# Skipping the per-tile bias loads of the routed experts when a parity slot keeps its expert (SP weight and bias loading)

A Trainium2 kernel in raw Bass, reviewed for correctness before it was run.

## The reference

~~~python
import numpy as np
import jax
import jax.numpy as jnp
def _softmax(x, axis=-1):
    return jax.nn.softmax(x, axis=axis)
def _gelu(x):
    return jax.nn.gelu(x, approximate=True)
def _silu(x):
    return jax.nn.silu(x)
def _sigmoid(x):
    return jax.nn.sigmoid(x)
def _layernorm(x, axis=-1, eps=1e-05):
    m = jnp.mean(x, axis=axis, keepdims=True)
    v = jnp.var(x, axis=axis, keepdims=True)
    return (x - m) / jnp.sqrt(v + eps)
def _scatter_add(tgt, idx, src, axis=0):
    return tgt.at[idx].add(src)
def _segment_sum(src, seg, n):
    return jax.ops.segment_sum(src, seg, n)
kernel_name = 'mk_prb_d1_jaxref_r4_463ead'
def setup_inputs(seed: int=0):
    np.random.seed(seed)
    _w = jnp.asarray
    def _L0_attn_setup():
        import jax, jax.numpy as jnp
        import numpy as np
        B, S, D, DV = (1, 1024, 256, 256)
        key = jax.random.key(seed)
        kq, kk, kv, ks, kp = jax.random.split(key, 5)
        return {'q': jax.random.normal(kq, (B, S, D), dtype=jnp.float32), 'k': jax.random.normal(kk, (B, S, D), dtype=jnp.float32), 'v': jax.random.normal(kv, (B, S, DV), dtype=jnp.float32), 'scale_factor': jax.random.normal(ks, (1,), dtype=jnp.float32), 'dropout_p': jax.random.uniform(kp, (1,), dtype=jnp.float32)}
    _L0_attn_in = _L0_attn_setup()
    def _L0_ffn_setup():
        import jax, jax.numpy as jnp
        import numpy as np
        import math
        N_EMBD = 256
        HIDDEN = 4 * N_EMBD
        N_EXPERTS = 8
        TOP_K = 2
        B, T = (4, 512)
        def new_gelu(x):
            c = math.sqrt(2.0 / math.pi)
            return 0.5 * x * (1.0 + jnp.tanh(c * (x + 0.044715 * x * x * x)))
        def _moe_forward(x, Wfc_s, bfc_s, Wproj_s, bproj_s, Wr, Wfc, bfc, Wproj, bproj):
            Bb, Tt, C = x.shape
            xf = x.reshape(Bb * Tt, C)
            N = Bb * Tt
            shared = new_gelu(xf @ Wfc_s + bfc_s) @ Wproj_s + bproj_s
            logits = xf @ Wr
            probs = jax.nn.softmax(logits, axis=-1)
            topk_p, topk_i = jax.lax.top_k(probs, TOP_K)
            topk_p = topk_p / jnp.sum(topk_p, axis=-1, keepdims=True)
            gate = jnp.zeros((N, N_EXPERTS), dtype=xf.dtype)
            gate = gate.at[jnp.arange(N)[:, None], topk_i].add(topk_p)
            routed = jnp.zeros_like(xf)
            for e in range(N_EXPERTS):
                h = new_gelu(xf @ Wfc[e] + bfc[e]) @ Wproj[e] + bproj[e]
                routed = routed + h * gate[:, e:e + 1]
            return (shared + routed).reshape(Bb, Tt, C)
        key = jax.random.key(seed)
        ks = jax.random.split(key, 10)
        s = 0.02
        return {'x': jax.random.normal(ks[0], (B, T, N_EMBD), dtype=jnp.float32), 'Wfc_s': jax.random.normal(ks[1], (N_EMBD, HIDDEN), dtype=jnp.float32) * s, 'bfc_s': jnp.zeros((HIDDEN,), dtype=jnp.float32), 'Wproj_s': jax.random.normal(ks[2], (HIDDEN, N_EMBD), dtype=jnp.float32) * s, 'bproj_s': jnp.zeros((N_EMBD,), dtype=jnp.float32), 'Wr': jax.random.normal(ks[3], (N_EMBD, N_EXPERTS), dtype=jnp.float32) * s, 'Wfc': jax.random.normal(ks[4], (N_EXPERTS, N_EMBD, HIDDEN), dtype=jnp.float32) * s, 'bfc': jnp.zeros((N_EXPERTS, HIDDEN), dtype=jnp.float32), 'Wproj': jax.random.normal(ks[5], (N_EXPERTS, HIDDEN, N_EMBD), dtype=jnp.float32) * s, 'bproj': jnp.zeros((N_EXPERTS, N_EMBD), dtype=jnp.float32)}
    _L0_ffn_in = _L0_ffn_setup()
    _d = {'L0_attn_q': _L0_attn_in['q'], 'L0_attn_k': _L0_attn_in['k'], 'L0_attn_v': _L0_attn_in['v'], 'L0_attn_scale_factor': _L0_attn_in['scale_factor'], 'L0_attn_dropout_p': _L0_attn_in['dropout_p'], 'L0_ffn_Wfc_s': _L0_ffn_in['Wfc_s'], 'L0_ffn_bfc_s': _L0_ffn_in['bfc_s'], 'L0_ffn_Wproj_s': _L0_ffn_in['Wproj_s'], 'L0_ffn_bproj_s': _L0_ffn_in['bproj_s'], 'L0_ffn_Wr': _L0_ffn_in['Wr'], 'L0_ffn_Wfc': _L0_ffn_in['Wfc'], 'L0_ffn_bfc': _L0_ffn_in['bfc'], 'L0_ffn_Wproj': _L0_ffn_in['Wproj'], 'L0_ffn_bproj': _L0_ffn_in['bproj']}
    _x0 = _d['L0_attn_q']
    _d['L0_attn_q'] = jax.random.normal(jax.random.fold_in(jax.random.key(seed), 1), (8, 512, 256), dtype=_x0.dtype)
    del _x0
    return _d
def reference(L0_attn_q, L0_attn_k, L0_attn_v, L0_attn_scale_factor, L0_attn_dropout_p, L0_ffn_Wfc_s, L0_ffn_bfc_s, L0_ffn_Wproj_s, L0_ffn_bproj_s, L0_ffn_Wr, L0_ffn_Wfc, L0_ffn_bfc, L0_ffn_Wproj, L0_ffn_bproj):
    def _L0_attn_ref(q, k, v, scale_factor, dropout_p):
        import jax, jax.numpy as jnp
        import numpy as np
        B, S, D, DV = (1, 1024, 256, 256)
        b, s, d = q.shape
        step = s // 4
        scale = q[:, ::step].reshape(b, -1)
        qk = jnp.einsum('bsd,btd->bst', q, k)
        scaled_qk = qk * scale[:, None, :]
        softmax_qk = jax.nn.softmax(scaled_qk, axis=-1)
        return jnp.einsum('bst,btv->bsv', softmax_qk, v)
    def _L0_ffn_ref(x, Wfc_s, bfc_s, Wproj_s, bproj_s, Wr, Wfc, bfc, Wproj, bproj):
        import jax, jax.numpy as jnp
        import numpy as np
        import math
        N_EMBD = 256
        HIDDEN = 4 * N_EMBD
        N_EXPERTS = 8
        TOP_K = 2
        B, T = (4, 512)
        def new_gelu(x):
            c = math.sqrt(2.0 / math.pi)
            return 0.5 * x * (1.0 + jnp.tanh(c * (x + 0.044715 * x * x * x)))
        def _moe_forward(x, Wfc_s, bfc_s, Wproj_s, bproj_s, Wr, Wfc, bfc, Wproj, bproj):
            Bb, Tt, C = x.shape
            xf = x.reshape(Bb * Tt, C)
            N = Bb * Tt
            shared = new_gelu(xf @ Wfc_s + bfc_s) @ Wproj_s + bproj_s
            logits = xf @ Wr
            probs = jax.nn.softmax(logits, axis=-1)
            topk_p, topk_i = jax.lax.top_k(probs, TOP_K)
            topk_p = topk_p / jnp.sum(topk_p, axis=-1, keepdims=True)
            gate = jnp.zeros((N, N_EXPERTS), dtype=xf.dtype)
            gate = gate.at[jnp.arange(N)[:, None], topk_i].add(topk_p)
            routed = jnp.zeros_like(xf)
            for e in range(N_EXPERTS):
                h = new_gelu(xf @ Wfc[e] + bfc[e]) @ Wproj[e] + bproj[e]
                routed = routed + h * gate[:, e:e + 1]
            return (shared + routed).reshape(Bb, Tt, C)
        return _moe_forward(x, Wfc_s, bfc_s, Wproj_s, bproj_s, Wr, Wfc, bfc, Wproj, bproj)
    x = L0_attn_q
    xn = _layernorm(x, axis=-1)
    x = x + _L0_attn_ref(xn, L0_attn_k, L0_attn_v, L0_attn_scale_factor, L0_attn_dropout_p) + _L0_ffn_ref(xn, L0_ffn_Wfc_s, L0_ffn_bfc_s, L0_ffn_Wproj_s, L0_ffn_bproj_s, L0_ffn_Wr, L0_ffn_Wfc, L0_ffn_bfc, L0_ffn_Wproj, L0_ffn_bproj)
    return x
_drawn_inputs = setup_inputs
def setup_inputs(seed=0):
    import zlib
    import numpy as np
    out = dict(_drawn_inputs(seed))
    spreads = {'L0_ffn_bfc_s': (0.0, 0.305),
     'L0_ffn_bproj_s': (0.0, 0.1),
     'L0_ffn_bfc': (0.0, 0.444),
     'L0_ffn_bproj': (0.0, 0.1)}
    factors = {}
    for name, (base, spread) in spreads.items():
        noise = np.random.default_rng([zlib.crc32(name.encode()), seed]).standard_normal(out[name].shape)
        drawn = base * np.exp(spread * noise) if base else spread * noise
        out[name] = jnp.asarray(drawn.astype(out[name].dtype))
    for name, factor in factors.items():
        out[name] = (out[name] * factor).astype(out[name].dtype)
    return out
~~~

## The kernel before

This version passed the check below.

Parts that the change does not touch are left out, as marked.

~~~python
from contextlib import ExitStack, contextmanager
import concourse.bass as bass
from concourse import mybir
TOKENS, D = 4096, 256
BATCH, QLEN, KEYS = 8, 512, 1024
HID, EXPERTS, TOP = 1024, 8, 2
P = 128
TILE = 256
SUB = TILE // P
DC = D // P
HC = HID // P
BANKS = 4
SHARED = TOKENS // TILE
BLK_SHIFT = 7
BLOCKS = (TOKENS * TOP + EXPERTS * (P - 1)) // P
FULLS = (BLOCKS - EXPERTS) // 2
HALVES = BLOCKS - 2 * FULLS
ROUTED = FULLS + HALVES
MIXED = 2 * HALVES
CAP = TOKENS + P
SPARE = EXPERTS * CAP
QT = TOKENS // P
KC = KEYS // P
KH = KC // 2
WS = 256.0
EPS = 1e-5
ROW = 2 * D
ROWX = ROW + 4
QUADS = 4
QW = ROW // QUADS
NA = 8
R0 = NA
S3 = NA + ROUTED
GATHERS = 4
WARM = 31
X_LOADS = ((0, 1), (1, 1), (2, 2), (4, 4), (8, 4), (12, 4))
def is_half(j):
    return j < MIXED and j % 2 == 1
def moe_attention_block(nc, q, k, v, wfc_s, bfc_s, wproj_s, bproj_s, wr, wfc, bfc, wproj, bproj, out):
    f32, f16 = mybir.dt.float32, mybir.dt.float16
    i32, u32 = mybir.dt.int32, mybir.dt.uint32
    ALU = mybir.AluOpType
    ACT = mybir.ActivationFunctionType
    AX = mybir.AxisListType.X
    ds = bass.ds
    x_rows = q.rearrange("b s d -> (b s) d")
    out_rows = out.rearrange("b s d -> (b s) d")
# ... lines 48 to 53 left out
    def dram(name, shape, dt):
        return nc.dram_tensor(name, shape, dt, kind="Internal").ap()
    slots_x = dram("slots_x", (SPARE + TILE, ROWX), f16)
    tokens_y = dram("tokens_y", (TOP * TOKENS + TOP, D), f32)
    bias_e = dram("bias_e", (EXPERTS, D + 1), f32)
    key_scale = dram("key_scale", (SHARED, SUB * D), f32)
    wpack = dram("wpack", (EXPERTS * P, 4 * 2048), f16)
    k_pass = dram("k_pass", (KEYS, ROW), f16)
    bfct_d = dram("bfct_d", (P, EXPERTS * HC), f32)
    ctx = ExitStack()
    with ctx:
        def sb(name, shape, dt):
            return ctx.enter_context(nc.sbuf_tensor(name, shape, dt))
        def sem(name):
            return ctx.enter_context(nc.semaphore(name))
        def sem2(name):
            return [sem(name + "_even"), sem(name + "_odd")]
        def sb2(name, shape, dt):
            return [sb(name + str(n), shape, dt) for n in range(2)]
        ident_h = sb("ident_h", [P, P], f16)
        ident_f = sb("ident_f", [P, P], f32)
# ... lines 75 to 109 left out
        w_shared = sb2("w_shared", [P, 4096], f16)
        b_rows = sb("b_rows", [EXPERTS * HC + HC, P], f32)
        b_t = sb("b_t", [P, EXPERTS * HC + HC], f32)
        b_fc = sb2("b_fc", [P, HC], f32)
        b_pj = sb2("b_pj", [P, D + 1], f32)
        tail = sb2("tail", [P, SUB, 2], f32)
        to_i = sb2("to_i", [P, SUB], i32)
        b_pj_s = b_pj[0][0:EXPERTS, 0:D]
        b_both = sb("b_both", [EXPERTS, D + 1], f32)
        h32 = sb("h32", [P, HC, TILE], f32)
        h_split = sb2("h_split", [P, 2, HC, TILE], f16)
        cnt = sb("cnt", [P, EXPERTS], f32)
        cnt_i = sb("cnt_i", [P, EXPERTS], i32)
# ... lines 123 to 135 left out
        step_r = sb("step_r", [1, ROUTED], f32)
        tab_e = sb("tab_e", [1, ROUTED], i32)
        tab_x = sb("tab_x", [1, ROUTED], i32)
        tab_pad = sb("tab_pad", [1, EXPERTS], i32)
# ... lines 140 to 155 left out
        k_quad = [t[:, :].bitcast(f16).rearrange("p (t n) -> p t n", n=QW) for t in prob]
        w_fc = w_split
        w_pj = [t[:, :].bitcast(f16) for t in w_stage]
        k_split = [t[:, :, :, :].rearrange("p h c n -> p (h c n)").rearrange("p (c n) -> p c n", c=KH) for t in p_t]
        stages = [t[:, :] for t in w_stage] + [y_rows[:, :, :, :].rearrange("p g k d -> p (g k d)"),
# ... lines 161 to 163 left out
        ps_h = ctx.enter_context(nc.psum_tensor("ps_h", [P, BANKS * 512], f32))
        ps_v = ctx.enter_context(nc.psum_tensor("ps_v", [P, 1024], f32))
        ps_t = ctx.enter_context(nc.psum_tensor("ps_t", [P, 1024], f32))
# ... lines 167 to 171 left out
        def lg_ps(bank):
            return bank[:, 0:SUB * 2 * EXPERTS]
        def rk_ps(bank):
            return bank[:, 32:32 + SUB * EXPERTS]
        cn_ps = side[0][:, 48:48 + EXPERTS]
        bt_ps = misc[:, 128:128 + EXPERTS * HC + HC]
        s_const = sem("s_const")
        s_bias_in = sem("s_bias_in")
# ... lines 180 to 190 left out
        s_xs_in = sem2("s_xs_in")
        s_wfc_in = sem2("s_wfc_in")
        s_bfc_in = sem2("s_bfc_in")
        s_wpj_in = sem2("s_wpj_in")
        s_bpjx_in = sem2("s_bpjx_in")
        s_kv_in = sem2("s_kv_in")
        s_sc_in = sem2("s_sc_in")
# ... lines 198 to 225 left out
        s_row_tail = sem("s_row_tail")
        s_bias_e = sem("s_bias_e")
        s_wsc = sem("s_wsc")
        s_whi = sem("s_whi")
        s_wlo = sem("s_wlo")
        s_mm1 = sem("s_mm1")
        s_gelu = sem("s_gelu")
        s_hhi = sem("s_hhi")
        s_hlo = sem("s_hlo")
        s_mm2 = sem("s_mm2")
        s_ev = sem("s_ev")
        s_kv_hi = sem("s_kv_hi")
        s_kv_lo = sem("s_kv_lo")
# ... lines 239 to 256 left out
        LNA, RA, RB, TABLE = 5, 9, 6, 32
        CONSTS = 17
        PAD_ROWS, STEP_E = 2, TABLE - 7
        def chain(eng, s, start):
# ... lines 261 to 263 left out
            def link(ins, wait=False):
                ins.then_inc(s, 1)
                at[0] = at[0] + 1
                if wait:
                    settle()
            return link, settle
        def wait_ge(eng, s, value):
            eng.wait_ge(s, value)
            eng.nop(nofuse=True)
        @contextmanager
        def pairs(eng, first, end):
            with eng.Fori(0, (end - first) // 2) as m:
                yield eng.snap(m * 2 + first)
        def nth(n, par, each=16):
            return (n - par) * (each // 2) + each
        def rows(ap, first, n):
            return ap[ds(first, n), :].rearrange("(a p) d -> p a d", p=P)
        JOBS = 2 * EXPERTS
        SLOW = 10
        def scale_slot(n):
            return 2 * n if n < SLOW else 2 * SLOW + (n - SLOW) + (n - SLOW) // 3
        def hi_slot(n):
            return 2 * n + 1 if n < SLOW else scale_slot(n)
        def lo_slot(n, half):
            return 2 * n + 2 + half if n < SLOW else scale_slot(n) + 2
        LATE = list(range(NA * SUB, QT)) + list(range(NA * SUB))
        SUMS = (range(0, 5), range(5, 10), range(10, 15), range(15, 20), range(20, 24), range(24, 28), range(28, 32), ())
        def scattered(j, par, mixed):
            if mixed:
                return j * 24 + par * 8
            return j * 32 - 16 * HALVES
        def x_half(i, hl):
            return x_split[i % 3][:, :, 0:ROW].rearrange("p a (f h c) -> p h a f c", h=2, c=DC)[:, hl]
        def k_half(h, hl):
            return k_split[h].rearrange("p k (f h c) -> p h k f c", h=2, c=DC)[:, hl]
        def k_rowwise(h):
            return prob[h][:, :].rearrange("p (k c f) -> p k f c", k=KH, c=DC)
        def by_chunk(t):
            return t[:, :, :].rearrange("p a (c f) -> p a f c", c=DC)
        HH = HID // 2
        def half_cols(w, h, at=0):
            return w[:, at:at + DC * HID].rearrange("p (c n) -> p c n", c=DC)[:, :, h * HH:(h + 1) * HH]
        block = ctx.enter_context(nc.Block())
        @block.sync
        def _(sp):
# ... lines 309 to 312 left out
            def load_job(n):
# ... lines 314 to 320 left out
                elif n == 3:
                    wait_ge(sp, s_hlo, BANKS * NA)
                else:
                    wait_ge(sp, s_wlo, 2 * (n - 2))
                if n < EXPERTS:
                    src = wfc_rows[n * D:(n + 1) * D, :].rearrange("(c p) n -> p c n", p=P)
                else:
                    src = wproj_rows[(n - EXPERTS) * HID:(n - EXPERTS + 1) * HID, :].rearrange("(c p) n -> p c n", p=P)
                sp.dma_start(stages[n % 4].rearrange("p (c n) -> p c n", c=DC if n < EXPERTS else HC), src
                             ).then_inc(s_w_in[n % 4], 16)
            def store_job(n):
                wait_ge(sp, s_wlo, 2 * (n + 2))
                if n < EXPERTS:
                    dst = wpack[n * P:(n + 1) * P, 0:4096]
                else:
                    dst = wpack[(n - EXPERTS) * P:(n - EXPERTS + 1) * P, 4096:8192]
                sp.dma_start(dst, splits[n % 4]).then_inc(s_w_out[n % 4], 16)
            def store_row(i):
                par = i % 2
# ... lines 340 to 342 left out
            def load_scale(b):
# ... lines 344 to 347 left out
                src = key_scale[2 * b:2 * b + 2, :].rearrange("r n -> (r n)")
                sp.dma_start(scale_b[b % 2][:, :], src.partition_broadcast(P)).then_inc(s_sc_in[b % 2], 16)
            load_x(0)
            for h in range(2):
                sp.dma_start(half_cols(w_stage[0], h),
                             wfc_s[:, h * HH:(h + 1) * HH].rearrange("(c p) n -> p c n", p=P)).then_inc(s_w0_in[h], 16)
            sp.dma_start(wr32[:, :, :], wr.rearrange("(c p) e -> p c e", p=P)).then_inc(s_wr_in, 16)
            sp.dma_start(b_rows[0:EXPERTS * HC, :], bfc_rows).then_inc(s_bias_in, 16)
            sp.dma_start(b_rows[EXPERTS * HC:, :], bfc_s_rows).then_inc(s_bias_in, 16)
            load_x(1)
            sp.dma_start(w_stage[1][:, :].rearrange("p (c n) -> p c n", c=HC),
                         wproj_s.rearrange("(c p) n -> p c n", p=P)).then_inc(s_wproj_in, 16)
            sp.dma_start(b_pj_s[:, :], bproj_s.partition_broadcast(EXPERTS)).then_inc(s_bpj_in, 16)
            sp.dma_start(b_both[:, 0:D], bproj).then_inc(s_bpj_in, 16)
            load_x(2)
            wait_ge(sp, s_const, CONSTS)
            for a in range(SUB):
                sp.dma_start(rows(slots_x, SPARE + a * P, P), zeros[:, :, :]).then_inc(s_pad, 16)
            store_row(0)
            for n in range(2):
                sp.dma_start(prob[n][:, :].rearrange("p (c n) -> p c n", c=KH), rows(k_rows, n * KH * P, KH * P)
                             ).then_inc(s_kv_in[0], 16)
            load_job(0)
            wait_ge(sp, s_bt, 1)
            sp.dma_start(bfct_d, b_t[:, 0:EXPERTS * HC]).then_inc(s_bt_out, 16)
            wait_ge(sp, s_bias, 1)
            sp.dma_start(bias_e, b_both[:, :]).then_inc(s_bias_e, 16)
            load_x(3)
            store_row(1)
            for i in range(1, NA):
                if i == 1:
                    load_scale(0)
                if i == 2:
                    sp.dma_start(v_stage, rows(v_rows, 0, KEYS)).then_inc(s_kv_in[1], 16)
                if i == 3:
                    load_x(4)
                if i == 4:
                    load_scale(1)
                if i == 5:
                    load_x(5)
                if i in (3, 4):
                    h = i - 3
                    wait_ge(sp, s_kv_lo, h + 1)
                    sp.dma_start(rows(k_pass, h * KH * P, KH * P), k_split[h]).then_inc(s_k_out[h], 16)
                if i in (4, 5):
                    h = i - 4
                    wait_ge(sp, s_k_out[h], 16)
                    for qd in range(QUADS):
                        src = k_pass[h * KH * P:(h + 1) * KH * P, qd * QW:(qd + 1) * QW].rearrange("(b t) f -> t b f", t=32)
                        sp.dma_start(k_quad[h][qd * 32:(qd + 1) * 32, :, :], src).then_inc(s_k_in[h], 16)
                store_row(i + 1)
                if i == 1:
                    load_job(1)
                if i == 6:
                    load_job(2)
            held = [sp.alloc_register(f"held{n}") for n in range(2)]
            other = [sp.alloc_register(f"other{n}") for n in range(2)]
            row_at = [sp.alloc_register(f"row_at{n}") for n in range(2)]
            def expert_of(j):
                return sp.value_load(tab_e[0:1, ds(j, 1)], min_val=0, max_val=EXPERTS - 1)
            def load_weights(j_par, e, dst, first_col, loaded, always):
                def load():
                    sp.dma_start(dst[:, :], wpack[ds(e * P, P), first_col:first_col + 4096]).then_inc(loaded, 16)
                if always:
                    load()
                else:
                    with sp.If(sp.snap(other[j_par]) != 0):
                        load()
                    with sp.Else():
                        sp.sem_inc(loaded, 16)
            def load_fc(j, par, first=False):
                if not first:
                    wait_ge(sp, s_mm1, BANKS * (R0 + j - 1))
                e = expert_of(j)
                if not first:
                    sp.reg_alu(other[par], held[par], e, ALU.subtract)
                sp.reg_mov(held[par], e)
                load_weights(par, e, w_fc[par], 0, s_wfc_in[par], first)
                if not first:
                    wait_ge(sp, s_gelu, BANKS * (R0 + j - 1))
                sp.dma_start(b_fc[par][:, :], bfct_d[:, ds(e * HC, HC)]).then_inc(s_bfc_in[par], 16)
            def load_pj(j, par, first=False):
                if not first:
                    wait_ge(sp, s_mm2, 2 * (R0 + j - 1))
                e = sp.snap(held[par], min_val=0, max_val=EXPERTS - 1)
                load_weights(par, e, w_pj[par], 4096, s_wpj_in[par], first)
                if not first:
                    wait_ge(sp, s_ev, 2 * (R0 + j - 1))
                if first:
                    wait_ge(sp, s_bias_e, 16)
                sp.dma_start(b_pj[par][:, :], bias_e[ds(e, 1), :].rearrange("e n -> (e n)").partition_broadcast(P)
                             ).then_inc(s_bpjx_in[par], 16)
            def load_slots(j, par, half, first=False):
                if not first:
                    wait_ge(sp, s_xt2, j - 1)
                r = sp.value_load(tab_x[0:1, ds(j, 1)], min_val=0, max_val=SPARE)
                sp.reg_mov(row_at[par], r)
                n = P if half else TILE
                for qd in range(QUADS if first else QUADS // 2):
                    src = slots_x[ds(r, n), qd * QW:(qd + 1) * QW].rearrange("(b t) f -> t b f", t=32)
                    sp.dma_start(x_quad[par][qd * 32:(qd + 1) * 32, 0:n // 32, :], src).then_inc(s_xs_in[par], 16)
            def load_tail(j, par, half, first=False):
                if not first:
                    wait_ge(sp, s_to, j - 1)
                r = sp.snap(row_at[par], min_val=0, max_val=SPARE)
                subs = 1 if half else SUB
                sp.dma_start(tail[par][:, 0:subs, :].bitcast(f16),
                             slots_x[ds(r, subs * P), ROW:].rearrange("(a p) d -> p a d", p=P)).then_inc(s_tail[par], 16)
            for u in range(QT):
                k, phase = u // 3, u % 3
                i = NA + 1 + k
                if phase == 1 and i < SHARED:
                    store_row(i)
                if u == 0:
                    load_job(3)
                for n in range(JOBS):
                    if u == lo_slot(n, 1) + 1:
                        store_job(n)
                        if n + 4 < JOBS:
                            load_job(n + 4)
                if u % 4 == 2 and u // 4 + 2 < BATCH:
                    load_scale(u // 4 + 2)
                if u == 24:
                    wait_ge(sp, s_table, PAD_ROWS)
                    for e in range(EXPERTS):
                        first_pad = sp.value_load(tab_pad[0:1, e:e + 1], min_val=0, max_val=SPARE - P)
                        sp.dma_start(rows(slots_x, first_pad, P), zeros[:, :, :]).then_inc(s_pad, 16)
                if u == 27:
                    wait_ge(sp, s_table, TABLE)
                    wait_ge(sp, s_bt_out, 16)
                    for n in range(4):
                        wait_ge(sp, s_w_out[n], 16 * (EXPERTS // 4))
                    wait_ge(sp, s_w_out[0], 16 * (JOBS // 4))
                    load_fc(0, 0, first=True)
                    for par in range(2):
                        wait_ge(sp, s_scat[par], 32 * SHARED)
                    wait_ge(sp, s_pad, 16 * (EXPERTS + SUB))
# ... lines 485 to 493 left out
            def body2(j, par, slots=None, this=False):
                if j is not LAST:
                    load_fc(j + 1, 1 - par)
                load_tail(j, par, this, first=isinstance(j, int) and j == 1)
                if slots is not None:
                    load_slots(j + 2, par, *slots)
                load_pj(j, par, first=isinstance(j, int) and j == 1)
            LAST = ROUTED - 1
            body2(1, 1, slots=(is_half(3),), this=True)
            body2(2, 0, slots=(is_half(4),))
            with pairs(sp, 3, MIXED - 3) as j:
                body2(j, 1, slots=(True,), this=True)
                body2(j + 1, 0, slots=(False,))
            for j in range(MIXED - 3, MIXED + 2):
                body2(j, j % 2, slots=(is_half(j + 2),), this=is_half(j))
            with pairs(sp, MIXED + 2, ROUTED - 2) as j:
                body2(j, 0, slots=(False,))
                body2(j + 1, 1, slots=(False,))
# ... lines 512 to 525 left out
            for g in range(SHARED - NA):
# ... lines 527 to 532 left out
                for a in range(SUB):
                    u = (NA + g) * SUB + a
                    wait_ge(sp, s_gated, 2 * LATE.index(u) + 2)
                    wait_ge(sp, s_ev, 2 * (S3 + g) + a + 1)
                    store_out(u)
            wait_ge(sp, s_out, 16 * QT)
        @block.gpsimd
        def _(pool):
# ... lines 541 to 574 left out
            def split_w_lo(m, piece):
                src, dst = stages[(m - 2) % 4], splits[(m - 2) % 4]
                if piece == 0:
                    wait_ge(pool, s_whi, m)
                at = piece * 1024
                g.tensor_tensor(dst[:, 2048 + at:3072 + at], src[:, at:at + 1024], dst[:, at:at + 1024],
                                ALU.subtract).then_inc(s_wlo, 1)
            def scatter(i):
# ... lines 583 to 615 left out
            def scatter_y(j, par, mixed=False, first=False):
                wait_ge(pool, s_to, j + 1)
                wait_ge(pool, s_ev, 2 * (R0 + j) + 2)
                for a in range(1 if mixed and par else SUB):
                    if not first or a:
                        wait_ge(pool, s_y_out, scattered(j, par, mixed) + 16 * a)
                    g.indirect_dma_start(tokens_y, bass.IndirectOffsetOnAxis(ap=to_i[par][:, a:a + 1], axis=0),
                                         y_sb[par][:, a, :], None).then_inc(s_y_out, 16)
            scatter_y(0, 0, True, first=True)
            scatter_y(1, 1, True)
            with pairs(pool, 2, MIXED) as j:
                scatter_y(j, 0, True)
                scatter_y(j + 1, 1, True)
            with pairs(pool, MIXED, ROUTED) as j:
                scatter_y(j, 0)
                scatter_y(j + 1, 1)
        @block.scalar
        def _(act):
# ... lines 634 to 637 left out
            def split_w_hi(m):
                n = m - 2
                src, dst = stages[n % 4], splits[n % 4]
                act.wait_ge(s_wsc, m - 1)
                if n in (2, 3):
                    act.wait_ge(s_mm2, 2 * NA)
                if n >= 4:
                    act.wait_ge(s_w_out[n % 4], 16 * (n // 4))
                nc.scalar.copy(dst[:, 0:2048], src).then_inc(s_whi, 1)
            def split_x_hi(i):
                par = i % 2
# ... lines 649 to 653 left out
            def load_quads(j, par, half):
                act.wait_ge(s_xt2, j - 1)
                act.nop(nofuse=True)
                r = act.value_load(tab_x[0:1, ds(j, 1)], min_val=0, max_val=SPARE)
                n = P if half else TILE
                for qd in range(QUADS // 2, QUADS):
                    src = slots_x[ds(r, n), qd * QW:(qd + 1) * QW].rearrange("(b t) f -> t b f", t=32)
                    act.dma_start(x_quad[par][qd * 32:(qd + 1) * 32, 0:n // 32, :], src).then_inc(s_xs_in[par], 16)
            def gelu(t, par, bias, first=False, n=TILE, banks=range(BANKS)):
                for b in banks:
                    act.wait_ge(s_mm1, BANKS * t + b + 1)
                    if not first:
                        act.wait_ge(s_hlo, BANKS * (t - 1) + b + 1)
                    for half in range(2):
                        hc = 2 * b + half
                        ins = nc.scalar.activation(h32[:, hc, 0:n], ps_h[:, hc * TILE:hc * TILE + n],
                                                   ACT.Gelu_apprx_tanh, bias=bias[:, hc:hc + 1], scale=1.0 / WS)
                    ins.then_inc(s_gelu, 1)
                    if b == 0 and not (isinstance(t, int) and t < 2):
                        act.wait_ge(s_mm2, 2 * (t - 1))
                    act.wait_ge(s_gelu, BANKS * t + b + 1)
                    nc.scalar.copy(h_split[par][:, 0, 2 * b:2 * b + 2, 0:n], h32[:, 2 * b:2 * b + 2, 0:n]).then_inc(s_hhi, 1)
            b_s = b_t[:, EXPERTS * HC:EXPERTS * HC + HC]
            act.wait_ge(s_const, CONSTS)
            nc.scalar.activation(gap_exp[:, 0:SUB], neg_half[:, :], ACT.Gelu_apprx_tanh).then_inc(s_warm, 1)
# ... lines 679 to 722 left out
            def step2(j, par, half=False, following=None):
                if following is not None:
                    load_quads(j + 2, par, following)
                act.wait_ge(s_bfc_in[par], nth(j, par))
                gelu(R0 + j, par, b_fc[par], n=P if half else TILE)
            exp(0)
            exp(1)
            for u in range(QT):
                p_hi(u)
                if u == 30:
                    act.wait_ge(s_bfc_in[0], 16)
                    act.wait_ge(s_wlo, 2 * (JOBS + 1))
                    act.wait_ge(s_w_out[2], 16 * (JOBS // 4))
                    gelu(R0, 0, b_fc[0], banks=(0, 1))
                if u % 3 == 1 and NA + 1 + u // 3 < SHARED:
                    split_x_hi(NA + 1 + u // 3)
# ... lines 739 to 745 left out
                if u == 24:
                    act.wait_ge(s_ra, RA * SHARED)
                    act.wait_ge(s_warm, 1)
                    nc.scalar.activation(gap_exp[:, :], gap_all[:, :], ACT.Exp, scale=1.0 / WS).then_inc(s_gexp, 1)
            gelu(R0, 0, b_fc[0], banks=(2, 3))
            load_quads(2, 0, False)
            act.wait_ge(s_w_out[3], 16 * (JOBS // 4))
            with pairs(act, 1, MIXED - 1) as j:
                step2(j, 1, half=True, following=True)
                step2(j + 1, 0, following=False)
            step2(MIXED - 1, 1, half=True, following=False)
            step2(MIXED, 0, following=False)
            with pairs(act, MIXED + 1, ROUTED - 3) as j:
                step2(j, 1, following=False)
                step2(j + 1, 0, following=False)
# ... lines 761 to 766 left out
        def _(dve):
# ... lines 768 to 776 left out
            def front_a(stat=None, route=None, bank=misc):
                if stat is not None:
                    i, par = stat, stat % 2
                    lna, lna_settle = chain(dve, s_lna, i * LNA)
                    wait_x(i)
                    lna(ve.bn_stats(stats[:, 0, :], acc[:, i * SUB, :]))
                if route is not None:
                    r, rpar = route, route % 2
                    ra, ra_settle = chain(dve, s_ra, r * RA)
                    dve.wait_ge(s_logit, r + 1)
                    ra(ve.tensor_reduce(logits[:, :, :], lg_ps(bank).rearrange("p (a h e) -> p a e h", a=SUB, h=2), AX, ALU.add))
                if stat is not None:
                    lna(ve.bn_stats(stats[:, 1, :], acc[:, i * SUB + 1, :]))
                if route is not None:
                    ra_settle()
                    for a in range(SUB):
                        ra(ve.max(top_v[:, a, :], logits[:, a, :]))
                    ra_settle()
                    for a in range(SUB):
                        ra(ve.max_index(top_i[:, a, :], top_v[:, a, :], logits[:, a, :]))
                if stat is not None:
                    lna_settle()
                    for a in range(SUB):
                        lna(ve.bn_aggr(mean_var[par][:, a, :], stats[:, a, :]))
                if route is not None:
                    ra_settle()
                    exp_r = exp_all[:, r * SUB * TOP:(r + 1) * SUB * TOP]
                    ra(ve.tensor_copy(exp_r.rearrange("p (a k) -> p a k", a=SUB), top_i[:, :, 0:TOP]))
                if stat is not None:
                    lna_settle()
                    lna(ve.tensor_scalar(var_eps[par][:, :], mean_var[par][:, :, 1], EPS, None, ALU.add))
                if route is not None:
                    ra_settle()
                    ra(ve.tensor_tensor(chosen[:, :, :, :].rearrange("p a k e -> p (a k) e"),
# ... lines 811 to 848 left out
            def front_b(norm=None, split=None, route=None, bank=misc):
                if norm is not None:
                    normalize(norm)
                if route is not None:
                    slots_first(route, bank)
                if split is not None:
                    split_x_lo(split)
                if route is not None:
                    slots_rest(route)
            def split_h(t, par, n=TILE, banks=range(BANKS)):
                for b in banks:
                    dve.wait_ge(s_hhi, BANKS * t + b + 1)
                    ve.tensor_tensor(h_split[par][:, 1, 2 * b:2 * b + 2, 0:n], h32[:, 2 * b:2 * b + 2, 0:n],
                                     h_split[par][:, 0, 2 * b:2 * b + 2, 0:n], ALU.subtract).then_inc(s_hlo, 1)
            def evict_shared(i, t, part=None):
                for a in range(SUB) if part is None else (part,):
                    u = i * SUB + a
                    dve.wait_ge(s_mm2, 2 * t + a + 1)
                    ve.scalar_tensor_tensor(out=acc[:, u, :], in0=ps_y[a][:, :], scalar=1.0 / WS,
                                            in1=acc[:, u, :], op0=ALU.mult, op1=ALU.add).then_inc(s_ev, 1)
            front_a(stat=0)
            normalize(0)
# ... lines 871 to 980 left out
            def tables(u):
# ... lines 982 to 1018 left out
                if u == 26:
                    settle()
                    in_order(tab_e, step_e, EXPERTS - 1)
                    for kind, lo, hi in kinds:
                        link(ve.tensor_tensor(past_up[:, lo:hi, :], past[:, lo:hi, :],
# ... lines 1024 to 1033 left out
            def turn_slots(j, par, n=TILE):
                dve.wait_ge(s_xs_in[par], nth(j, par, 16 * QUADS))
                if not (isinstance(j, int) and j < 2):
                    dve.wait_ge(s_mm1, BANKS * (R0 + j - 1))
                ve.transpose(x_t[:, par, :, 0:n].rearrange("p c (b t) -> p b c t", t=32),
                             x_quad[par][:, 0:n // 32, :].rearrange("p b (r c) -> p b c r", r=32)).then_inc(s_xt2, 1)
            for u in range(QT):
# ... lines 1041 to 1063 left out
                if u == 31:
                    split_h(R0, 0, banks=(0, 1))
                tables(u)
            finish(QT - 2)
            finish(QT - 1)
            split_h(R0, 0, banks=(2, 3))
            def evict(t, par, bias, subs=SUB, first=False):
                for a in range(subs):
                    dve.wait_ge(s_mm2, 2 * t + a + 3 - subs)
                    ve.scalar_tensor_tensor(out=y_sb[par][:, a, :], in0=ps_y[a][:, :], scalar=1.0 / WS,
                                            in1=bias[:, 0:D], op0=ALU.mult, op1=ALU.add).then_inc(s_ev, SUB // subs)
            def rows_of(j, par, half=False, mixed=False):
                subs = 1 if half else SUB
                dve.wait_ge(s_bpjx_in[par], nth(j, par))
                dve.wait_ge(s_tail[par], nth(j, par))
                if not (isinstance(j, int) and j < 2):
                    dve.wait_ge(s_y_out, scattered(j - 1, 1 - par, mixed))
                ve.scalar_tensor_tensor(out=to_i[par][:, 0:subs], in0=tail[par][:, 0:subs, 0], scalar=b_pj[par][:, D:D + 1],
                                        in1=tail[par][:, 0:subs, 1], op0=ALU.not_equal, op1=ALU.add).then_inc(s_to, 1)
            def evict2(j, par, half=False):
                evict(R0 + j, par, b_pj[par], 1 if half else SUB, first=isinstance(j, int) and j < 2)
            def body2(j, par, prev=False, this=False, following=False, mixed=True):
                n = P if this else TILE
                split_h(R0 + j, par, n, banks=(0, 1, 2))
                rows_of(j - 1, 1 - par, prev, mixed)
                turn_slots(j + 1, 1 - par, n=P if following else TILE)
                split_h(R0 + j, par, n, banks=(3,))
                evict2(j - 1, 1 - par, prev)
            body2(1, 1, this=True)
            body2(2, 0, prev=True, following=True)
            with pairs(dve, 3, MIXED - 1) as j:
                body2(j, 1, this=True)
                body2(j + 1, 0, prev=True, following=True)
# ... lines 1097 to 1099 left out
            body2(MIXED + 2, 0)
            with pairs(dve, MIXED + 3, ROUTED - 1) as j:
                body2(j, 1, mixed=False)
                body2(j + 1, 0, mixed=False)
            split_h(R0 + ROUTED - 1, 1)
            rows_of(ROUTED - 2, 0)
            rows_of(ROUTED - 1, 1)
# ... lines 1107 to 1117 left out
            for i in range(NA, SHARED):
# ... lines 1119 to 1122 left out
                else:
                    if i > NA + 1:
                        dve.wait_ge(s_gated, TOP * SUMS[i - NA - 1][0])
                    evict_shared(i - 1, t - 1)
                    dve.wait_ge(s_ev, 2 * t)
                    for p in SUMS[i - NA - 1]:
                        add_routed(p)
# ... lines 1130 to 1132 left out
        def _(pe):
            mm = nc.tensor.matmul
            TERMS = ((0, 0), (0, 1), (1, 0))
# ... lines 1136 to 1181 left out
            def up_banks(t, x, w, banks, cols=TILE):
                wv = w[:, :].rearrange("p (h c n) -> p h c n", h=2, c=DC)
                for b in banks:
                    if isinstance(t, int) and t == R0:
                        pe.wait_ge(s_mul, QT - 1 + b // 2)
                    elif not (isinstance(t, int) and t == 0):
                        pe.wait_ge(s_gelu, BANKS * (t - 1) + b + 1)
                    for hc in (2 * b, 2 * b + 1):
                        n = 0
# ... lines 1191 to 1195 left out
                    ins.then_inc(s_mm1, 1)
            def up_shared(i, t, banks=range(BANKS)):
                pe.wait_ge(s_xt, i + 1)
                up_banks(t, x_t[:, i, :, :], w_shared[0], banks)
            def down(t, par, w, subs=range(SUB), each=1):
                pe.wait_ge(s_hlo, BANKS * (t + 1))
                wv = w[:, :].rearrange("p (h c n) -> p h c n", h=2, c=HC)
                for a in subs:
                    if isinstance(t, int) and t == R0:
                        pe.wait_ge(s_fin, QT - 1 + a)
                    elif not (isinstance(t, int) and t == 0):
                        pe.wait_ge(s_ev, 2 * (t - 1) + a + 1)
                    n = 0
                    for wl, xl in TERMS:
# ... lines 1210 to 1254 left out
            def down_first(a, terms):
                wv = w_shared[1][:, :].rearrange("p (h c n) -> p h c n", h=2, c=HC)
                pe.wait_ge(s_hlo, BANKS)
                for n in terms:
                    wl, xl = TERMS[n]
# ... lines 1260 to 1281 left out
            def scores(u):
# ... lines 1283 to 1286 left out
                else:
                    pe.wait_ge(s_k_t, KC // 2)
                    pe.wait_ge(s_gelu, BANKS * (NA - 1) + 2 * par + 2)
                for half in range(2):
                    n = 0
# ... lines 1292 to 1320 left out
            def side_work(u):
# ... lines 1322 to 1324 left out
                if phase < 2 and i - 1 < SHARED:
                    if u < 2:
                        pe.wait_ge(s_ev, 2 * NA)
                    else:
                        pe.wait_ge(s_fin, u - 1)
# ... lines 1330 to 1337 left out
            def values(u):
                par = u % 2
                if u < 2:
                    pe.wait_ge(s_kv_lo, 3)
                    pe.wait_ge(s_ev, 2 * NA)
                else:
                    pe.wait_ge(s_fin, u - 1)
# ... lines 1345 to 1353 left out
                ins.then_inc(s_pv, 1)
            def up2(j, par, half=False, banks=range(BANKS)):
                pe.wait_ge(s_xt2, j + 1)
                pe.wait_ge(s_wfc_in[par], nth(j, par))
                up_banks(R0 + j, x_t[:, par, :, :], w_fc[par], banks, cols=P if half else TILE)
            def down2(j, par, half=False):
                pe.wait_ge(s_wpj_in[par], nth(j, par))
                if half:
                    down(R0 + j, par, w_pj[par], subs=(0,), each=SUB)
# ... lines 1363 to 1399 left out
_INS = ["L0_attn_q", "L0_attn_k", "L0_attn_v", "L0_ffn_Wfc_s", "L0_ffn_bfc_s", "L0_ffn_Wproj_s", "L0_ffn_bproj_s",
        "L0_ffn_Wr", "L0_ffn_Wfc", "L0_ffn_bfc", "L0_ffn_Wproj", "L0_ffn_bproj"]
_OUTS = [((8, 512, 256), "float32")]
def kernel(**inputs):
# ... lines 1404 to 1409 left out
    for name in _INS:
        a = _np.ascontiguousarray(inputs[name])
        arrays[f"in_{name}_dram"] = a
        args.append(nc.dram_tensor(f"in_{name}_dram", a.shape, _mybir.dt.from_np(a.dtype), kind="ExternalInput").ap())
    for n, (shape, dtype) in enumerate(_OUTS):
        dt = _mybir.dt.from_np(_np.dtype(dtype))
        args.append(nc.dram_tensor(f"out_{n}_dram", shape, dt, kind="ExternalOutput").ap())
# ... lines 1417 to 1420 left out
~~~

## The change

In the routed phase the SP queue already skips reloading an expert's weights when the tile two steps earlier in the same parity slot used the same expert. This change extends the skip to the two bias rows, `b_fc[par]` and `b_pj[par]`. A common helper `load_changed` either issues both DMAs, or adds 16 to both semaphores so that the consumers' counts stay the same. The waits that protect the old bias contents move into the branch that overwrites them, so an unchanged expert costs SP neither those DMAs nor those waits.

~~~diff
--- before.py
+++ after.py
@@ -399,45 +399,48 @@
                 if i == 1:
                     load_job(1)
                 if i == 6:
                     load_job(2)
+            def expert_of(j):
+                return sp.value_load(tab_e[0:1, ds(j, 1)], min_val=0, max_val=EXPERTS - 1)
             held = [sp.alloc_register(f"held{n}") for n in range(2)]
             other = [sp.alloc_register(f"other{n}") for n in range(2)]
             row_at = [sp.alloc_register(f"row_at{n}") for n in range(2)]
-            def expert_of(j):
-                return sp.value_load(tab_e[0:1, ds(j, 1)], min_val=0, max_val=EXPERTS - 1)
-            def load_weights(j_par, e, dst, first_col, loaded, always):
-                def load():
-                    sp.dma_start(dst[:, :], wpack[ds(e * P, P), first_col:first_col + 4096]).then_inc(loaded, 16)
-                if always:
-                    load()
+            def load_changed(par, loads, sems, first):
+                if first:
+                    loads()
                 else:
-                    with sp.If(sp.snap(other[j_par]) != 0):
-                        load()
+                    with sp.If(sp.snap(other[par]) != 0):
+                        loads()
                     with sp.Else():
-                        sp.sem_inc(loaded, 16)
+                        for s in sems:
+                            sp.sem_inc(s, 16)
             def load_fc(j, par, first=False):
                 if not first:
                     wait_ge(sp, s_mm1, BANKS * (R0 + j - 1))
                 e = expert_of(j)
                 if not first:
                     sp.reg_alu(other[par], held[par], e, ALU.subtract)
                 sp.reg_mov(held[par], e)
-                load_weights(par, e, w_fc[par], 0, s_wfc_in[par], first)
-                if not first:
-                    wait_ge(sp, s_gelu, BANKS * (R0 + j - 1))
-                sp.dma_start(b_fc[par][:, :], bfct_d[:, ds(e * HC, HC)]).then_inc(s_bfc_in[par], 16)
+                def loads():
+                    sp.dma_start(w_fc[par][:, :], wpack[ds(e * P, P), 0:4096]).then_inc(s_wfc_in[par], 16)
+                    if not first:
+                        wait_ge(sp, s_gelu, BANKS * (R0 + j - 1))
+                    sp.dma_start(b_fc[par][:, :], bfct_d[:, ds(e * HC, HC)]).then_inc(s_bfc_in[par], 16)
+                load_changed(par, loads, (s_wfc_in[par], s_bfc_in[par]), first)
             def load_pj(j, par, first=False):
                 if not first:
                     wait_ge(sp, s_mm2, 2 * (R0 + j - 1))
+                else:
+                    wait_ge(sp, s_bias_e, 16)
                 e = sp.snap(held[par], min_val=0, max_val=EXPERTS - 1)
-                load_weights(par, e, w_pj[par], 4096, s_wpj_in[par], first)
-                if not first:
-                    wait_ge(sp, s_ev, 2 * (R0 + j - 1))
-                if first:
-                    wait_ge(sp, s_bias_e, 16)
-                sp.dma_start(b_pj[par][:, :], bias_e[ds(e, 1), :].rearrange("e n -> (e n)").partition_broadcast(P)
-                             ).then_inc(s_bpjx_in[par], 16)
+                def loads():
+                    sp.dma_start(w_pj[par][:, :], wpack[ds(e * P, P), 4096:8192]).then_inc(s_wpj_in[par], 16)
+                    if not first:
+                        wait_ge(sp, s_ev, 2 * (R0 + j - 1))
+                    sp.dma_start(b_pj[par][:, :], bias_e[ds(e, 1), :].rearrange("e n -> (e n)").partition_broadcast(P)
+                                 ).then_inc(s_bpjx_in[par], 16)
+                load_changed(par, loads, (s_wpj_in[par], s_bpjx_in[par]), first)
             def load_slots(j, par, half, first=False):
                 if not first:
                     wait_ge(sp, s_xt2, j - 1)
                 r = sp.value_load(tab_x[0:1, ds(j, 1)], min_val=0, max_val=SPARE)
~~~

## The check

The check is the build for the chip, then a run in the instruction-level simulator with its race detector on. The run must end, and the outputs must be finite and agree with the reference within bounds. The ways it can end:

A. it passes
B. a data race: two accesses to the same memory (SBUF, PSUM or DRAM) that nothing orders, a PSUM bank conflict among them
C. a semaphore race: a wait that different increments can meet, or an increment or clear that is not ordered with a wait and can change what the wait sees
D. deadlock or hang: instructions wait on each other for ever, whether the build finds the cycle, the simulator stops, or the run times out
E. NaN or inf turns up in an output or on the way
F. wrong values: finite, but they differ from the reference by more than the check allows
G. a read of memory that was never written or still holds another tile's data, or an access out of bounds
H. the build refuses the kernel: no space, an operand or instruction that the hardware rules do not allow, or a check of the builder such as low-precision accumulation
I. the chip stops the program with an error

## The review, before the run

Sizes: BLOCKS = 71, FULLS = 31, HALVES = 9, ROUTED = 40, MIXED = 18. With about 1024 assignments per expert, an expert has about four full tiles. Parity 0 of the mixed section (j = 0, 2, …, 16) therefore repeats an expert on most trips, and the branch is taken both ways.

**Counts.** Every trip adds 16 to each of `s_wfc_in`, `s_bfc_in`, `s_wpj_in` and `s_bpjx_in`, by DMA or by `sp.sem_inc(s, 16)`. The waits at `nth(j, par)` are still reached, so no hang follows from the totals.

**Buffer contents.** After start-up only these DMAs write `b_fc[par]` and `b_pj[par]`. An unchanged expert leaves the right bias, including column D of `b_pj`. `held`/`other` are set as before.

**Overwrites.** In the If branch `b_fc` is still written after `s_gelu >= BANKS*(R0+j-1)`, and `b_pj` after `s_ev >= 2*(R0+j-1)`. Both protect the previous readers.

**`s_wfc_in` and `s_wpj_in` in Else.** `load_fc(j)` first waits for `s_mm1` of tile j-2, and PE reached that only after waiting on `s_wfc_in[par]` for j-2. `s_mm2` covers `s_wpj_in` in the same way. Safe, as before.

**`s_bpjx_in` in Else.** Its consumer is DVE's `rows_of(j-2)`. `s_mm2` does not cover it. However, `load_tail(j)` runs earlier in the same `body2` and waits `s_to >= j-1`, which `rows_of(j-2)` raises after its `s_bpjx_in` wait. Safe.

**`s_bfc_in` in Else: the place to trust least.** Its consumer is ACT: `act.wait_ge(s_bfc_in[par], nth(j, par))`. The old code waited for `s_gelu` of tile j-2 before every bias DMA. That wait also proved that ACT had consumed the earlier increment of this semaphore. The wait now sits only inside `loads()`, so Else has nothing but the `s_mm1` wait.

Suppose tile 8 changes expert and tile 10 keeps it. Tile 8's bias DMA takes `s_bfc_in[0]` from 64 to 80, and ACT waits for nth(8, 0) = 80. `load_fc(10)` waits for `s_mm1 >= BANKS*(R0+9)`, the up matmuls of tile 8. Those need tile 8's weights, its transposed slots and tile 7's gelu. None of these needs tile 8's bias or ACT's wait at 80.

SP's other preceding waits do not close the gap:
- `load_slots(10)` waits `s_xt2 >= 9`.
- `load_tail(8)` waits `s_to >= 7`.
- `load_pj(8)` waits for `s_mm2` of tile 6.

SP can therefore add 16 while the bias DMA is still in flight: 64 + 16 = 80. ACT's wait is then met by the wrong increment, and `gelu` may read the old `b_fc`. Issuing the bias DMA earlier on the same queue gives no completion order; the Trainium skill's DMA page says dependent work must wait for the full completion semaphore, and warns about two sources filling one count.

In actual timing the small bias DMA should land long before this, so the values are probably right. The order, however, is unproved, and the race detector should object. The pattern recurs whenever a changed tile is followed by an unchanged one in its parity, which also happens in the full-tile section.

**Remaining items.** `load_pj(first)` now waits for `s_bias_e` before the weight DMA as well, which only delays it. The move of `expert_of` has no effect. The wait values `BANKS*(R0+j-1)` and `2*(R0+j-1)` are first evaluated outside the If. Shapes, dtypes and arithmetic are unchanged, with no new PSUM or SBUF use.

Chances: A 0.16, B 0.06, C 0.71, D 0.02, E 0.01, F 0.02, G 0.01, H 0.01, I 0.00.

Forecast: C.

## The result

The version failed with a semaphore race.

~~~text
SemaphoreRace: Activation (I-11300) waits for semaphore $131 s_bfc_in_odd >= 48, which can be met by SP (I-933) (incremented it to 48) and also by SP (I-936) (incremented it to 64): on hardware the wait may pass after either.
~~~

## The repair

A later version passed the same check. Against the failing version:

~~~diff
--- before.py
+++ after.py
@@ -399,53 +399,60 @@
                 if i == 1:
                     load_job(1)
                 if i == 6:
                     load_job(2)
             def expert_of(j):
                 return sp.value_load(tab_e[0:1, ds(j, 1)], min_val=0, max_val=EXPERTS - 1)
             held = [sp.alloc_register(f"held{n}") for n in range(2)]
             other = [sp.alloc_register(f"other{n}") for n in range(2)]
             row_at = [sp.alloc_register(f"row_at{n}") for n in range(2)]
-            def load_changed(par, loads, sems, first):
-                if first:
-                    loads()
-                else:
-                    with sp.If(sp.snap(other[par]) != 0):
-                        loads()
-                    with sp.Else():
-                        for s in sems:
-                            sp.sem_inc(s, 16)
             def load_fc(j, par, first=False):
                 if not first:
                     wait_ge(sp, s_mm1, BANKS * (R0 + j - 1))
                 e = expert_of(j)
                 if not first:
                     sp.reg_alu(other[par], held[par], e, ALU.subtract)
                 sp.reg_mov(held[par], e)
-                def loads():
+                def load():
                     sp.dma_start(w_fc[par][:, :], wpack[ds(e * P, P), 0:4096]).then_inc(s_wfc_in[par], 16)
                     if not first:
                         wait_ge(sp, s_gelu, BANKS * (R0 + j - 1))
                     sp.dma_start(b_fc[par][:, :], bfct_d[:, ds(e * HC, HC)]).then_inc(s_bfc_in[par], 16)
-                load_changed(par, loads, (s_wfc_in[par], s_bfc_in[par]), first)
+                if first:
+                    load()
+                else:
+                    with sp.If(sp.snap(other[par]) != 0):
+                        load()
+                    with sp.Else():
+                        sp.sem_inc(s_wfc_in[par], 16)
+                        wait_ge(sp, s_gelu, BANKS * (R0 + j - 1))
+                        sp.sem_inc(s_bfc_in[par], 16)
             def load_pj(j, par, first=False):
                 if not first:
                     wait_ge(sp, s_mm2, 2 * (R0 + j - 1))
                 else:
                     wait_ge(sp, s_bias_e, 16)
                 e = sp.snap(held[par], min_val=0, max_val=EXPERTS - 1)
-                def loads():
+                def load():
                     sp.dma_start(w_pj[par][:, :], wpack[ds(e * P, P), 4096:8192]).then_inc(s_wpj_in[par], 16)
                     if not first:
                         wait_ge(sp, s_ev, 2 * (R0 + j - 1))
                     sp.dma_start(b_pj[par][:, :], bias_e[ds(e, 1), :].rearrange("e n -> (e n)").partition_broadcast(P)
                                  ).then_inc(s_bpjx_in[par], 16)
-                load_changed(par, loads, (s_wpj_in[par], s_bpjx_in[par]), first)
+                if first:
+                    load()
+                else:
+                    with sp.If(sp.snap(other[par]) != 0):
+                        load()
+                    with sp.Else():
+                        sp.sem_inc(s_wpj_in[par], 16)
+                        wait_ge(sp, s_ev, 2 * (R0 + j - 1))
+                        sp.sem_inc(s_bpjx_in[par], 16)
             def load_slots(j, par, half, first=False):
                 if not first:
                     wait_ge(sp, s_xt2, j - 1)
                 r = sp.value_load(tab_x[0:1, ds(j, 1)], min_val=0, max_val=SPARE)
                 sp.reg_mov(row_at[par], r)
                 n = P if half else TILE
                 for qd in range(QUADS if first else QUADS // 2):
                     src = slots_x[ds(r, n), qd * QW:(qd + 1) * QW].rearrange("(b t) f -> t b f", t=32)
                     sp.dma_start(x_quad[par][qd * 32:(qd + 1) * 32, 0:n // 32, :], src).then_inc(s_xs_in[par], 16)
~~~

## Which parts matter

Each of these was run through the same check:

- the repair without its part at lines 408 to 416 (from `def load_changed(par, loads, sems, first):`) of the failing version: passed the check

## Why

**The fault.** The failing version hands the bias counters to the unchanged-expert branch without the wait that used to stand before every bias increment after a slot's first. In the Else of `load_changed`, `for s in sems:` / `sp.sem_inc(s, 16)` raises `s_bfc_in[par]` with only `wait_ge(sp, s_mm1, BANKS * (R0 + j - 1))` ahead of it in `load_fc`. The line `wait_ge(sp, s_gelu, BANKS * (R0 + j - 1))` moved into `loads()`, so it runs only when the expert changed.

**What the lost wait proved.** ACT's `step2` waits `act.wait_ge(s_bfc_in[par], nth(j, par))` and then runs `gelu(R0 + j, ...)`, which raises `s_gelu` to `BANKS * (R0 + j + 1)`. Waiting for `BANKS * (R0 + j - 1)` in `load_fc(j)` therefore shows that ACT has passed its bias wait for tile j-2. `s_mm1` does not show this. The up matmuls of tile j-2 need that tile's weights and transposed slots and the gelu of tile j-3, but not the bias of tile j-2.

**The numbers in the message.** `nth(n, 1)` is 8(n-1)+16, so the wait for 48 is for tile 5 and the count 64 belongs to tile 7. Before tile 5's increment the odd semaphore stands at 32. In SP's Fori from 3, both increments come from the same call, `load_fc(j + 1, 1 - par)` in the second `body2` of a trip: tile 5 on the first trip, tile 7 on the second.

Tile 7's increment must be the Else `sem_inc`. In the If branch the bias DMA still follows the `s_gelu` wait, which would have put it after ACT's wait for 48.

The two instruction numbers differ by three although both trips run the same emitted code. This fits I-933 being the bias DMA in If and I-936 the `sem_inc` in Else. The numbering itself is an inference. On that reading tile 5 changed expert and tile 7 kept it. The Else can then add 16 to 32 and meet the wait for 48 while tile 5's bias DMA is still in flight. ACT could start the gelu on the previous `b_fc[1]`.

**The repair.** In the Else of `load_fc` it places `wait_ge(sp, s_gelu, BANKS * (R0 + j - 1))` before `sp.sem_inc(s_bfc_in[par], 16)`. Tile 7's increment then comes after ACT has passed tile 5's wait, so only tile 5's own increment can meet 48. This restores the missing order and is a cure, not a silencing. `s_wfc_in` is still raised before the new wait, which is safe. `load_fc` has already waited for `s_mm1` of tile j-2, and PE raises that only after consuming that tile's weight count.

**What is not part of the cure.** Leaving the unused `load_changed` in place still passed the check, so deleting it does nothing.

The repair also adds `wait_ge(sp, s_ev, 2 * (R0 + j - 1))` to the Else of `load_pj`. By the code this looks unnecessary for ordering. In the same `body2`, `load_tail(j)` first waits `s_to` for `j - 1`, which `rows_of(j-2)` raises after its own wait on `s_bpjx_in`. No run removed that line, so its need is not settled.

Keeping `load_changed` for `load_pj` and repairing only the Else of `load_fc` would be the smallest version this reading supports (not run).

## On a chip

It could do harm: if the Else increment came before the bias DMA had landed, ACT could apply the previous expert's `b_fc` and give wrong values with no error. This rests on the code and on the Trainium skill's DMA page, which says that issue order on a queue gives no completion order and that a later DMA's increments on a shared semaphore can fill the count early; a `sem_inc` from the sequencer fills it in the same way. Whether the actual timing ever opens that window is not shown.

## The review in hindsight

The review named both the letter and the cause. The deciding step was to ask, for each semaphore raised in Else, which earlier wait proves the previous consumer has passed. It cleared `s_wfc_in` and `s_wpj_in` by `s_mm1` and `s_mm2`, and `s_bpjx_in` by `s_to`. For `s_bfc_in` it found that "Else has nothing but the `s_mm1` wait", and it checked that PE's up matmuls do not depend on the bias.

Its worked case, 64 + 16 = 80 on the even semaphore for tiles 8 and 10, is an assumed pair of experts. The run reported the same pattern on the odd semaphore at 48 and 64, tiles 5 and 7. The review had said the pattern recurs whenever a changed tile is followed by an unchanged one in its parity.

The remark that the small DMA "should land long before this" is a timing estimate that no run shown measures. The forecast did not rest on it.

## What to carry to other kernels

When a load is made conditional and the skip branch raises its semaphore by hand, that increment needs the same proof as the load that the previous consumer has already passed its wait, or else, where an earlier load's increment on that semaphore may still be in flight, proof that it has landed in full, such as a wait for its full count. A wait that guards a buffer against overwriting may also be the only thing ordering the semaphore's next increment, so check both roles before moving it into one branch. Do this for each semaphore separately: here `s_mm1` covers the weight count but not the bias count raised beside it.
